# Redistribution of the row-maximum matmuls over the pieces of a slot and their interleaving with the query projection in a two-layer cross-attention kernel

A Trainium2 kernel in raw Bass, reviewed for correctness before it was run.

## The reference

~~~python
import numpy as np
import jax
import jax.numpy as jnp
def _softmax(x, axis=-1):
    return jax.nn.softmax(x, axis=axis)
def _gelu(x):
    return jax.nn.gelu(x, approximate=True)
def _silu(x):
    return jax.nn.silu(x)
def _sigmoid(x):
    return jax.nn.sigmoid(x)
def _layernorm(x, axis=-1, eps=1e-05):
    m = jnp.mean(x, axis=axis, keepdims=True)
    v = jnp.var(x, axis=axis, keepdims=True)
    return (x - m) / jnp.sqrt(v + eps)
def _scatter_add(tgt, idx, src, axis=0):
    return tgt.at[idx].add(src)
def _segment_sum(src, seg, n):
    return jax.ops.segment_sum(src, seg, n)
kernel_name = 'mk_xattn_seq_d2_seqx_r4_cb2633'
def setup_inputs(seed: int=0):
    np.random.seed(seed)
    _w = jnp.asarray
    def _rec_inputs():
        import jax
        import jax.numpy as jnp
        _rk = jax.random.key(seed)
        x = 7.22e-05 + 1 * jax.random.normal(jax.random.fold_in(_rk, 1), (32, 112, 512), jnp.float32)
        _lenS = 112 - jax.random.randint(jax.random.fold_in(_rk, 7), (32,), 0, max(1, 112 // 4) + 1, jnp.int32)
        _lenS2 = 375 - jax.random.randint(jax.random.fold_in(_rk, 8), (32,), 0, max(1, 375 // 4) + 1, jnp.int32)
        _ctx_2048P = jax.random.normal(jax.random.fold_in(_rk, 11), (32, 16, 512), jnp.float32)
        _ctx_2048c = jax.random.dirichlet(jax.random.fold_in(_rk, 511), 0.3 * jnp.ones((16,), jnp.float32), (32, 375))
        _ctx_2048t = jnp.einsum('bsk,bkd->bsd', _ctx_2048c, _ctx_2048P)
        _ctx_2048t = _ctx_2048t * jax.lax.rsqrt(jnp.mean(jnp.square(_ctx_2048t)) + 1e-12) * 0.953939
        ctx_2048 = 4.13588e-05 + 0.999923 * (_ctx_2048t + 0.3 * jax.random.normal(jax.random.fold_in(_rk, 611), (32, 375, 512), jnp.float32))
        _validS = jnp.arange(112)[None, :] < _lenS[:, None]
        _validS2 = jnp.arange(375)[None, :] < _lenS2[:, None]
        _causal = jnp.tril(jnp.ones((112, 112), dtype=bool))
        mask_Bx1xSxS2_ff0 = jnp.where(jnp.ones((32, 1, 112, 375), dtype=bool), 0.0, -1000000000.0).astype(jnp.float32)
        return (x, ctx_2048, mask_Bx1xSxS2_ff0)
    x, ctx_2048, mask_Bx1xSxS2_ff0 = _rec_inputs()
    def _L0_xattn_setup():
        import jax, jax.numpy as jnp
        import numpy as np
        H = 512
        NH = 32
        KVH = 8
        HD = H // NH
        GROUPS = NH // KVH
        EPS = 1e-06
        B, L, S = (4, 256, 256)
        def _gqa_forward(hidden_state, encoder_hidden_state, encoder_attention_mask, Wq, bq, Wk, bk, Wv, bv, Wo, bo, gamma, beta):
            b, l, _ = hidden_state.shape
            s = encoder_hidden_state.shape[1]
            q = hidden_state @ Wq + bq
            k = encoder_hidden_state @ Wk + bk
            v = encoder_hidden_state @ Wv + bv
            q = q.reshape(b, l, KVH, GROUPS, HD).transpose(0, 2, 3, 1, 4)
            k = k.reshape(b, s, KVH, HD).transpose(0, 2, 1, 3)
            v = v.reshape(b, s, KVH, HD).transpose(0, 2, 1, 3)
            scale = 1.0 / jnp.sqrt(jnp.asarray(HD, q.dtype))
            scores = jnp.einsum('bkgld,bksd->bkgls', q, k) * scale
            scores = scores + encoder_attention_mask[:, :, None, :, :]
            attn = jax.nn.softmax(scores, axis=-1)
            out = jnp.einsum('bkgls,bksd->bkgld', attn, v)
            out = out.transpose(0, 3, 1, 2, 4).reshape(b, l, H)
            out = out @ Wo + bo
            x = out + hidden_state
            mu = jnp.mean(x, axis=-1, keepdims=True)
            var = jnp.var(x, axis=-1, keepdims=True)
            return (x - mu) * jax.lax.rsqrt(var + EPS) * gamma + beta
        key = jax.random.key(seed)
        ks = jax.random.split(key, 12)
        sd = 0.02
        return {'hidden_state': jax.random.normal(ks[0], (B, L, H), jnp.float32), 'encoder_hidden_state': jax.random.normal(ks[1], (B, S, H), jnp.float32), 'encoder_attention_mask': jnp.zeros((B, 1, L, S), jnp.float32), 'Wq': jax.random.normal(ks[2], (H, H), jnp.float32) * sd, 'bq': jnp.zeros((H,), jnp.float32), 'Wk': jax.random.normal(ks[3], (H, KVH * HD), jnp.float32) * sd, 'bk': jnp.zeros((KVH * HD,), jnp.float32), 'Wv': jax.random.normal(ks[4], (H, KVH * HD), jnp.float32) * sd, 'bv': jnp.zeros((KVH * HD,), jnp.float32), 'Wo': jax.random.normal(ks[5], (H, H), jnp.float32) * sd, 'bo': jnp.zeros((H,), jnp.float32), 'gamma': jnp.ones((H,), jnp.float32), 'beta': jnp.zeros((H,), jnp.float32)}
    _L0_xattn_all = _L0_xattn_setup()
    _L0_xattn_in = {k: v for k, v in _L0_xattn_all.items() if k in ('Wq', 'bq', 'Wk', 'bk', 'Wv', 'bv', 'Wo', 'bo', 'gamma', 'beta')}
    del _L0_xattn_all
    def _L1_xattn_setup():
        import jax, jax.numpy as jnp
        import numpy as np
        H = 512
        NH = 32
        KVH = 8
        HD = H // NH
        GROUPS = NH // KVH
        EPS = 1e-06
        B, L, S = (4, 256, 256)
        def _gqa_forward(hidden_state, encoder_hidden_state, encoder_attention_mask, Wq, bq, Wk, bk, Wv, bv, Wo, bo, gamma, beta):
            b, l, _ = hidden_state.shape
            s = encoder_hidden_state.shape[1]
            q = hidden_state @ Wq + bq
            k = encoder_hidden_state @ Wk + bk
            v = encoder_hidden_state @ Wv + bv
            q = q.reshape(b, l, KVH, GROUPS, HD).transpose(0, 2, 3, 1, 4)
            k = k.reshape(b, s, KVH, HD).transpose(0, 2, 1, 3)
            v = v.reshape(b, s, KVH, HD).transpose(0, 2, 1, 3)
            scale = 1.0 / jnp.sqrt(jnp.asarray(HD, q.dtype))
            scores = jnp.einsum('bkgld,bksd->bkgls', q, k) * scale
            scores = scores + encoder_attention_mask[:, :, None, :, :]
            attn = jax.nn.softmax(scores, axis=-1)
            out = jnp.einsum('bkgls,bksd->bkgld', attn, v)
            out = out.transpose(0, 3, 1, 2, 4).reshape(b, l, H)
            out = out @ Wo + bo
            x = out + hidden_state
            mu = jnp.mean(x, axis=-1, keepdims=True)
            var = jnp.var(x, axis=-1, keepdims=True)
            return (x - mu) * jax.lax.rsqrt(var + EPS) * gamma + beta
        key = jax.random.key(seed)
        ks = jax.random.split(key, 12)
        sd = 0.02
        return {'hidden_state': jax.random.normal(ks[0], (B, L, H), jnp.float32), 'encoder_hidden_state': jax.random.normal(ks[1], (B, S, H), jnp.float32), 'encoder_attention_mask': jnp.zeros((B, 1, L, S), jnp.float32), 'Wq': jax.random.normal(ks[2], (H, H), jnp.float32) * sd, 'bq': jnp.zeros((H,), jnp.float32), 'Wk': jax.random.normal(ks[3], (H, KVH * HD), jnp.float32) * sd, 'bk': jnp.zeros((KVH * HD,), jnp.float32), 'Wv': jax.random.normal(ks[4], (H, KVH * HD), jnp.float32) * sd, 'bv': jnp.zeros((KVH * HD,), jnp.float32), 'Wo': jax.random.normal(ks[5], (H, H), jnp.float32) * sd, 'bo': jnp.zeros((H,), jnp.float32), 'gamma': jnp.ones((H,), jnp.float32), 'beta': jnp.zeros((H,), jnp.float32)}
    _L1_xattn_all = _L1_xattn_setup()
    _L1_xattn_in = {k: v for k, v in _L1_xattn_all.items() if k in ('Wq', 'bq', 'Wk', 'bk', 'Wv', 'bv', 'Wo', 'bo', 'gamma', 'beta')}
    del _L1_xattn_all
    return {'x': x, 'ctx_2048': ctx_2048, 'mask_Bx1xSxS2_ff0': mask_Bx1xSxS2_ff0, 'L0_xattn_Wq': _L0_xattn_in['Wq'], 'L0_xattn_bq': _L0_xattn_in['bq'], 'L0_xattn_Wk': _L0_xattn_in['Wk'], 'L0_xattn_bk': _L0_xattn_in['bk'], 'L0_xattn_Wv': _L0_xattn_in['Wv'], 'L0_xattn_bv': _L0_xattn_in['bv'], 'L0_xattn_Wo': _L0_xattn_in['Wo'], 'L0_xattn_bo': _L0_xattn_in['bo'], 'L0_xattn_gamma': _L0_xattn_in['gamma'], 'L0_xattn_beta': _L0_xattn_in['beta'], 'L1_xattn_Wq': _L1_xattn_in['Wq'], 'L1_xattn_bq': _L1_xattn_in['bq'], 'L1_xattn_Wk': _L1_xattn_in['Wk'], 'L1_xattn_bk': _L1_xattn_in['bk'], 'L1_xattn_Wv': _L1_xattn_in['Wv'], 'L1_xattn_bv': _L1_xattn_in['bv'], 'L1_xattn_Wo': _L1_xattn_in['Wo'], 'L1_xattn_bo': _L1_xattn_in['bo'], 'L1_xattn_gamma': _L1_xattn_in['gamma'], 'L1_xattn_beta': _L1_xattn_in['beta']}
def reference(x, ctx_2048, mask_Bx1xSxS2_ff0, L0_xattn_Wq, L0_xattn_bq, L0_xattn_Wk, L0_xattn_bk, L0_xattn_Wv, L0_xattn_bv, L0_xattn_Wo, L0_xattn_bo, L0_xattn_gamma, L0_xattn_beta, L1_xattn_Wq, L1_xattn_bq, L1_xattn_Wk, L1_xattn_bk, L1_xattn_Wv, L1_xattn_bv, L1_xattn_Wo, L1_xattn_bo, L1_xattn_gamma, L1_xattn_beta):
    import jax
    import jax.numpy as jnp
    def _L0_xattn_ref(hidden_state, encoder_hidden_state, encoder_attention_mask, Wq, bq, Wk, bk, Wv, bv, Wo, bo, gamma, beta):
        import jax, jax.numpy as jnp
        import numpy as np
        H = 512
        NH = 32
        KVH = 8
        HD = H // NH
        GROUPS = NH // KVH
        EPS = 1e-06
        B, L, S = (4, 256, 256)
        def _gqa_forward(hidden_state, encoder_hidden_state, encoder_attention_mask, Wq, bq, Wk, bk, Wv, bv, Wo, bo, gamma, beta):
            b, l, _ = hidden_state.shape
            s = encoder_hidden_state.shape[1]
            q = hidden_state @ Wq + bq
            k = encoder_hidden_state @ Wk + bk
            v = encoder_hidden_state @ Wv + bv
            q = q.reshape(b, l, KVH, GROUPS, HD).transpose(0, 2, 3, 1, 4)
            k = k.reshape(b, s, KVH, HD).transpose(0, 2, 1, 3)
            v = v.reshape(b, s, KVH, HD).transpose(0, 2, 1, 3)
            scale = 1.0 / jnp.sqrt(jnp.asarray(HD, q.dtype))
            scores = jnp.einsum('bkgld,bksd->bkgls', q, k) * scale
            scores = scores + encoder_attention_mask[:, :, None, :, :]
            attn = jax.nn.softmax(scores, axis=-1)
            out = jnp.einsum('bkgls,bksd->bkgld', attn, v)
            out = out.transpose(0, 3, 1, 2, 4).reshape(b, l, H)
            out = out @ Wo + bo
            x = out + hidden_state
            mu = jnp.mean(x, axis=-1, keepdims=True)
            var = jnp.var(x, axis=-1, keepdims=True)
            return (x - mu) * jax.lax.rsqrt(var + EPS) * gamma + beta
        return _gqa_forward(hidden_state, encoder_hidden_state, encoder_attention_mask, Wq, bq, Wk, bk, Wv, bv, Wo, bo, gamma, beta)
    def _L1_xattn_ref(hidden_state, encoder_hidden_state, encoder_attention_mask, Wq, bq, Wk, bk, Wv, bv, Wo, bo, gamma, beta):
        import jax, jax.numpy as jnp
        import numpy as np
        H = 512
        NH = 32
        KVH = 8
        HD = H // NH
        GROUPS = NH // KVH
        EPS = 1e-06
        B, L, S = (4, 256, 256)
        def _gqa_forward(hidden_state, encoder_hidden_state, encoder_attention_mask, Wq, bq, Wk, bk, Wv, bv, Wo, bo, gamma, beta):
            b, l, _ = hidden_state.shape
            s = encoder_hidden_state.shape[1]
            q = hidden_state @ Wq + bq
            k = encoder_hidden_state @ Wk + bk
            v = encoder_hidden_state @ Wv + bv
            q = q.reshape(b, l, KVH, GROUPS, HD).transpose(0, 2, 3, 1, 4)
            k = k.reshape(b, s, KVH, HD).transpose(0, 2, 1, 3)
            v = v.reshape(b, s, KVH, HD).transpose(0, 2, 1, 3)
            scale = 1.0 / jnp.sqrt(jnp.asarray(HD, q.dtype))
            scores = jnp.einsum('bkgld,bksd->bkgls', q, k) * scale
            scores = scores + encoder_attention_mask[:, :, None, :, :]
            attn = jax.nn.softmax(scores, axis=-1)
            out = jnp.einsum('bkgls,bksd->bkgld', attn, v)
            out = out.transpose(0, 3, 1, 2, 4).reshape(b, l, H)
            out = out @ Wo + bo
            x = out + hidden_state
            mu = jnp.mean(x, axis=-1, keepdims=True)
            var = jnp.var(x, axis=-1, keepdims=True)
            return (x - mu) * jax.lax.rsqrt(var + EPS) * gamma + beta
        return _gqa_forward(hidden_state, encoder_hidden_state, encoder_attention_mask, Wq, bq, Wk, bk, Wv, bv, Wo, bo, gamma, beta)
    x = _L0_xattn_ref(x, ctx_2048, mask_Bx1xSxS2_ff0, L0_xattn_Wq, L0_xattn_bq, L0_xattn_Wk, L0_xattn_bk, L0_xattn_Wv, L0_xattn_bv, L0_xattn_Wo, L0_xattn_bo, L0_xattn_gamma, L0_xattn_beta)
    x = _L1_xattn_ref(x, ctx_2048, mask_Bx1xSxS2_ff0, L1_xattn_Wq, L1_xattn_bq, L1_xattn_Wk, L1_xattn_bk, L1_xattn_Wv, L1_xattn_bv, L1_xattn_Wo, L1_xattn_bo, L1_xattn_gamma, L1_xattn_beta)
    return x
_drawn_inputs = setup_inputs
def setup_inputs(seed=0):
    import zlib
    import numpy as np
    out = dict(_drawn_inputs(seed))
    spreads = {'L0_xattn_bq': (0.0, 0.8),
     'L0_xattn_bk': (0.0, 0.8),
     'L0_xattn_bv': (0.0, 0.1),
     'L0_xattn_bo': (0.0, 0.1),
     'L0_xattn_gamma': (1.0, 0.2),
     'L0_xattn_beta': (0.0, 0.1),
     'L1_xattn_bq': (0.0, 0.8),
     'L1_xattn_bk': (0.0, 0.8),
     'L1_xattn_bv': (0.0, 0.1),
     'L1_xattn_bo': (0.0, 0.1),
     'L1_xattn_gamma': (1.0, 0.2),
     'L1_xattn_beta': (0.0, 0.1)}
    factors = {'L0_xattn_Wq': 7.785, 'L0_xattn_Wk': 7.647, 'L1_xattn_Wq': 7.666, 'L1_xattn_Wk': 7.548}
    for name, (base, spread) in spreads.items():
        noise = np.random.default_rng([zlib.crc32(name.encode()), seed]).standard_normal(out[name].shape)
        drawn = base * np.exp(spread * noise) if base else spread * noise
        out[name] = jnp.asarray(drawn.astype(out[name].dtype))
    for name, factor in factors.items():
        out[name] = (out[name] * factor).astype(out[name].dtype)
    return out
~~~

## The kernel before

This version passed the check below.

Parts that the change does not touch are left out, as marked.

~~~python
import concourse.bass as bass
from concourse import mybir
from contextlib import ExitStack
F32 = mybir.dt.float32
BF16 = mybir.dt.bfloat16
U32 = mybir.dt.uint32
I32 = mybir.dt.int32
ALU = mybir.AluOpType
ACT = mybir.ActivationFunctionType
AX_X = mybir.AxisListType.X
B, S, S2, D = 32, 112, 375, 512
NH, NKV, HD = 32, 8, 16
NG = NH // NKV
LAYERS = 2
PAR = 2
P = 128
DC = D // P
KC = 3
KCS = S2 // KC
GL = NG * S
SCALE = float(HD) ** -0.5
EPS = 1e-6
LOWEST = -3.0e38
UNITS = LAYERS * B // PAR
PER = B // PAR
TERMS = [(0, 0), (0, 1), (1, 0), (1, 1), (0, 2), (2, 0)]
NT = len(TERMS)
KT = NT * HD
PARTS = 3
KM = KT + PARTS
MLOADS = 4
MROW = B * S * S2 // (MLOADS * KCS)
BLOADS = 4
BROW = B * S * S2 // (BLOADS * P)
assert MROW * MLOADS * KCS == B * S * S2 == BROW * BLOADS * P
PIECES = 12
HALF = PIECES // 2
PAIRS = NH // 2
PAIRS_AT = [2, 2, 1, 2, 0, 1, 1, 1, 2, 2, 1, 1]
PAIR0 = [sum(PAIRS_AT[:k]) for k in range(PIECES + 1)]
HH = NH // 2
NSTACK = 2 * NT
assert KCS * KC == S2 and PAIR0[-1] == PAIRS and KM <= P and PAIR0[7] >= PAIRS // 2
def units(p, i):
    main = i
    ahead = i + p
    post = i - 1 + p
    proj = i + 1
    stored = i - 1
    return main, ahead, post, proj, stored
def exists(p, i):
    return tuple(0 <= n < UNITS for n in units(p, i))
def layers(p, i):
    return tuple(0 if n < PER else 1 for n in units(p, i))
def starts_layer(p, i):
    return isinstance(i, int) and (p, i) == (0, PER - 1)
def first_values(p, i):
    return isinstance(i, int) and (p, i) == (1, -1)
def first_outputs(p, i):
    return isinstance(i, int) and (p, i) == (1, 0)
def need(eng, sem, value):
    if isinstance(value, int) and value <= 0:
        return
    eng.wait_ge(sem, value)
def piece(k):
    half, chunk, pair = k // HALF, (k % HALF) // 2, k % 2
    return chunk, [4 * half + 2 * pair + j for j in range(2)]
def cross_attention_two_layers(nc, xT_d, x_d, ctxT_d, mask_d, mflat_d, W, out):
    y_d = nc.dram_tensor("y_mid", (B, S, D), F32, kind="Internal").ap()
    yT_d = nc.dram_tensor("yT_mid", (B, P, DC * S), F32, kind="Internal").ap()
    mbits_d = mflat_d.rearrange("n p m -> (n p m)").rearrange("(n p m) -> n p m", n=BLOADS, p=P)
    with ExitStack() as ctx:
        def sb(name, shape, dt=F32):
            return ctx.enter_context(nc.sbuf_tensor(name, shape, dt))
        def ps(name, shape, dt=F32):
            return ctx.enter_context(nc.psum_tensor(name, shape, dt))
        def sem(name):
            return ctx.enter_context(nc.semaphore(name))
        def two(make, name, *a):
            return [make(f"{name}{n}", *a) for n in range(2)]
        wq = two(sb, "wq", [P, DC, NG, P])
        wk = two(sb, "wk", [P, DC, P])
        wv = two(sb, "wv", [P, DC, P])
        wo = two(sb, "wo", [P, NG, D])
        bq = two(sb, "bq", [P, NG])
        bqs = two(sb, "bqs", [P, NG])
        bk = two(sb, "bk", [P, 1])
        bv = two(sb, "bv", [KCS, P])
# ... lines 89 to 91 left out
        ident = sb("ident", [P, P])
        ident4 = sb("ident4", [S, NG, S])
        negident = sb("negident", [S, S], BF16)
        neghalf = sb("neghalf", [S, 1])
# ... lines 96 to 101 left out
        mflag = sb("mflag", [1, 1], I32)
        ctxT = two(sb, "ctxT", [P, DC, S2])
        xT = two(sb, "xT", [P, DC, S])
        xin = two(sb, "xin", [S, D])
        mask = two(sb, "mask", [S, S2])
# ... lines 107 to 135 left out
        y = two(sb, "y", [S, D])
        yT = sb("yT", [P, DC, S])
        sc = [ps(f"sc{h}", [P, 512]) for h in range(2)]
        ms = [ps(f"ms{h}", [P, 2, 512]) for h in range(2)]
# ... lines 140 to 158 left out
        v_ps = two(sem, "v_ps")
        q_ps = two(sem, "q_ps")
        o_ps = two(sem, "o_ps")
        t_ps = two(sem, "t_ps")
# ... lines 163 to 176 left out
        m_rows = [two(sem, f"m_rows{p}") for p in range(2)]
        ms_ps = two(sem, "ms_ps")
        m_masked = two(sem, "m_masked")
        max_done = two(sem, "max_done")
# ... lines 181 to 198 left out
        NK, NQ, NV, NW = 2, 2, 2, (4, 10)
        block = ctx.enter_context(nc.Block())
        @block.sync
        def _(sp):
# ... lines 203 to 215 left out
            def load_xT(p, n, layer):
                b, before = batch(p, n, layer), count(n)
                turned = count(16 * (n - PER) + 16) if layer == 1 else 0
                need(sp, q_ps[p], before)
                need(sp, yT_out[p], turned)
                src = xT_d if layer == 0 else yT_d
# ... lines 222 to 235 left out
            def store_yT(p, n):
                b, made = batch(p, n, 0), count(n + 1)
                sp.wait_ge(yT_ready[p], made)
                sp.dma_start(yT_d[b], yT[:, :, :].rearrange("p a b -> p (a b)")).then_inc(yT_out[p], 16)
            def stack_terms(p, h, dst, src, which, of=range(PARTS)):
                for t, parts in enumerate(TERMS):
                    if parts[which] not in of:
                        continue
                    sp.dma_start(dst[HD * t:HD * t + HD, 4 * h:4 * h + 4, :].rearrange("d g n -> d (g n)"),
# ... lines 245 to 249 left out
            def slot(p, i, has, lay):
                main, ahead, post, proj, stored = units(p, i)
                m_ok, a_ok, p_ok, j_ok, s_ok = has
                o = 1 - p
                more = not isinstance(ahead, int) or 0 <= ahead + 1 < UNITS
                if j_ok:
                    keys, queries = count(proj + 1), count(2 * proj + 2)
                if a_ok:
                    load_mask(o, ahead, lay[1])
                    stack_terms(o, 1, ks[o], kp[o], 1)
                if a_ok:
                    stack_terms(o, 1, qs[o], qp, 0)
                if m_ok:
                    max_rows(p, 1, count(2 * main + 2))
                if s_ok:
                    store_y(p, stored, lay[4])
                if more and not (isinstance(ahead, int) and ahead + 1 == 0):
                    after = lay[3] if not isinstance(ahead, int) else 0 if ahead + 1 < PER else 1
                    load_ctx(o, ahead + 1, after)
                    load_xT(o, ahead + 1, after)
                if m_ok:
                    load_x(p, main, lay[0])
                if j_ok:
                    sp.wait_ge(k_p3[p], keys)
                    stack_terms(p, 0, ks[p], kp[p], 1)
                    sp.wait_ge(q_p1[p], queries)
                    stack_terms(p, 0, qs[p], qp, 0, of=(0,))
                if a_ok:
                    max_rows(o, 0, count(2 * ahead + 1))
                if j_ok:
                    sp.wait_ge(q_p2[p], queries)
                    stack_terms(p, 0, qs[p], qp, 0, of=(1,))
                    sp.wait_ge(q_p3[p], queries)
                    stack_terms(p, 0, qs[p], qp, 0, of=(2,))
                if s_ok and lay[4] == 0:
                    store_yT(p, stored)
# ... lines 286 to 323 left out
        def _(pool):
# ... lines 325 to 333 left out
            nc.gpsimd.affine_select(out=ident4[:, :, :], in_=ident4[:, :, :], compare_op=ALU.not_equal, fill=1.0,
                                    base=0, pattern=[[0, NG], [-1, S]], channel_multiplier=1).then_inc(idd, 1)
            nc.gpsimd.affine_select(out=negident[:, :], in_=negident[:, :], compare_op=ALU.not_equal, fill=-1.0,
                                    base=0, pattern=[[-1, S]], channel_multiplier=1).then_inc(idd, 1)
            def slot(p, i, has, lay):
                main, ahead, post, proj, stored = units(p, i)
                m_ok, a_ok, p_ok, j_ok, s_ok = has
                o = 1 - p
                if first_outputs(p, i):
# ... lines 343 to 345 left out
                def max_parts(u, h, n, before):
                    cols = mx[u][:, HH * h:HH * h + HH]
                    done = 4 * (2 * n + h)
                    pool.wait_ge(max_done[u], PAIRS * n + PAIRS // 2 * (h + 1))
                    if before is not None:
                        pool.wait_ge(mt_ps[before[0]], before[1])
                    nc.gpsimd.tensor_tensor(mp[:, 0, :], cols, zero[:, :].to_broadcast([S, HH]), ALU.add).then_inc(m_part[u], 1)
# ... lines 353 to 359 left out
                def weighted(h):
# ... lines 361 to 364 left out
                    nc.gpsimd.tensor_tensor(on[:, cols], oc[:, cols], orec[:, cols], ALU.mult).then_inc(on_ready[o], 1)
                if m_ok:
                    max_parts(p, 1, main, (p, 2 * main + 1))
                if s_ok:
                    pool.wait_ge(ln[p], 3 * (stored + 1))
                    nc.gpsimd.tensor_tensor(rstd[:, :], veps[:, :], neghalf[:, :], ALU.pow).then_inc(rs_ready[p], 1)
                if p_ok:
                    pool.wait_ge(x_in[o], 16 * (post + 1))
                    if s_ok:
                        pool.wait_ge(o_evac[p], stored + 1)
                    nc.gpsimd.tensor_tensor(res[:, :], xin[o][:, :], bo[lay[2]][:, :], ALU.add).then_inc(res_ready[o], 1)
                if j_ok:
                    pool.wait_ge(k_p1[p], proj + 1)
                    nc.gpsimd.tensor_tensor(kr[:, :], kf[:, :], kp[p][:, 0, :], ALU.subtract).then_inc(k_r[p], 1)
                    pool.wait_ge(k_p2[p], proj + 1)
                    nc.gpsimd.tensor_tensor(kp[p][:, 2, :], kr[:, :], kp[p][:, 1, :], ALU.subtract).then_inc(k_p3[p], 1)
                if p_ok:
                    weighted(0)
                if a_ok:
                    max_parts(o, 0, ahead, (p, 2 * main + 2) if m_ok else None)
                if j_ok:
                    for h in range(2):
                        cols = slice(GL // 2 * h, GL // 2 * (h + 1))
                        pool.wait_ge(q_p1[p], 2 * proj + h + 1)
                        nc.gpsimd.tensor_tensor(qr[:, cols], qf[:, cols], qp[:, 0, cols], ALU.subtract)\
                          .then_inc(q_r[p], 1)
                if p_ok:
                    weighted(1)
                if j_ok:
                    for h in range(2):
                        cols = slice(GL // 2 * h, GL // 2 * (h + 1))
# ... lines 396 to 400 left out
        def _(act):
            def slot(p, i, has, lay):
                main, ahead, post, proj, stored = units(p, i)
                m_ok, a_ok, p_ok, j_ok, s_ok = has
                o = 1 - p
                if starts_layer(p, i):
                    act.wait_ge(w_in[1], 16 * NW[1])
                    act.wait_ge(consts, 3)
                def exp(k):
                    if not m_ok:
                        return
                    if k == 0 and p_ok:
                        act.wait_ge(pv_ps[o], 2 * post + 1)
                    if k == HALF and p_ok:
                        act.wait_ge(pv_ps[o], 2 * post + 2)
                    for j in range(2):
# ... lines 417 to 419 left out
                def pv_out(u, h, n, before):
                    act.wait_ge(pv_ps[u], 2 * n + h + 1)
                    if before is not None:
                        need(act, sum_in[1 - u], 32 * before)
                        need(act, o_in[1 - u], 32 * before)
# ... lines 425 to 429 left out
                def m_out(u, h, n, before):
                    act.wait_ge(mt_ps[u], 2 * n + h + 1)
                    if before is not None:
                        need(act, m_rows[before[0]][1 - h], 16 * before[1])
                    nc.scalar.copy(mT[:, :], job[0:PARTS * HH, 0:S]).then_inc(mt_evac[u], 1)
                for k in range(PIECES):
                    exp(k)
                    if k == 0 and p_ok:
                        pv_out(o, 1, post, post + o)
                    if k == 1 and p_ok:
                        outputs(o, 1, post)
                    if k == 4 and j_ok:
                        act.wait_ge(k_ps[p], proj + 1)
                        if a_ok:
                            act.wait_ge(k_r[o], ahead + 1)
                        if m_ok:
                            act.wait_ge(stack[p][0], 16 * NSTACK * (main + 1))
                            act.wait_ge(stack[p][1], 16 * NSTACK * (main + 1))
# ... lines 448 to 450 left out
                        nc.scalar.copy(kp[p][:, 0, :], kf[:, :]).then_inc(k_p1[p], 1)
                    if k == 3 and m_ok:
                        m_out(p, 1, main, (p, main + 1))
                    if k == 5 and j_ok:
                        act.wait_ge(k_r[p], proj + 1)
                        nc.scalar.copy(kp[p][:, 1, :], kr[:, :]).then_inc(k_p2[p], 1)
                    if k == 6 and s_ok and lay[4] == 0:
                        act.wait_ge(t_ps[p], stored + 1)
                        if not isinstance(stored, int) or 2 * stored + p > 0:
                            need(act, yT_out[o], 16 * (stored + p))
                        nc.scalar.copy(yT[:, :, :].rearrange("p a b -> p (a b)"), pv[:, 0:GL])\
                          .then_inc(yT_ready[p], 1)
                    if k == 6 and j_ok:
                        act.wait_ge(q_ps[p], proj + 1)
                        if a_ok:
                            act.wait_ge(q_r[o], 2 * (ahead + 1))
                            act.wait_ge(stack[o][0], 16 * NSTACK * (ahead + 1))
                            act.wait_ge(stack[o][1], 16 * NSTACK * (ahead + 1))
                        for c in range(NG):
                            nc.scalar.activation(qf[:, S * c:S * c + S], job[:, S * c:S * c + S], ACT.Identity,
                                                 bias=bqs[lay[3]][:, c:c + 1], scale=SCALE).then_inc(q_evac[p], 1)
                        for h in range(2):
                            cols = slice(GL // 2 * h, GL // 2 * (h + 1))
                            act.wait_ge(q_evac[p], NG * proj + 2 * h + 2)
                            nc.scalar.copy(qp[:, 0, cols], qf[:, cols]).then_inc(q_p1[p], 1)
                    if k == 7 and m_ok:
                        pv_out(p, 0, main, main + p if p_ok else None)
                    if k == 7 and a_ok:
                        m_out(o, 0, ahead, (p, main + 1) if m_ok else None)
                    if k == 9 and m_ok:
                        if p_ok:
                            act.wait_ge(on_ready[o], 2 * post + 2)
                        outputs(p, 0, main)
                    if k == 8 and j_ok:
                        for h in range(2):
                            cols = slice(GL // 2 * h, GL // 2 * (h + 1))
# ... lines 487 to 494 left out
        def _(dve):
            nc.vector.memset(warm[:, :], 0.0).then_inc(warm_set, 1)
            for p in range(PAR):
                nc.vector.memset(qs[p][:, :, :].bitcast(U32), 0)
                nc.vector.memset(ks[p][:, :, :], 1.0)
                last = nc.vector.memset(vs[p][:, :, :, :, 1], 1.0)
            last.then_inc(consts, 1)
            dve.wait_ge(w_q, 16 * NQ)
            nc.vector.tensor_scalar(bqs[0][:, :], bq[0][:, :], SCALE, None, ALU.mult).then_inc(consts, 1)
# ... lines 504 to 512 left out
            def slots(masked):
                def slot(p, i, has, lay):
                    main, ahead, post, proj, stored = units(p, i)
                    m_ok, a_ok, p_ok, j_ok, s_ok = has
                    o = 1 - p
                    if first_values(p, i):
# ... lines 519 to 521 left out
                    if starts_layer(p, i + 1):
                        dve.wait_ge(w_in[1], 16 * NW[1])
                        nc.vector.tensor_scalar(bqs[1][:, :], bq[1][:, :], SCALE, None, ALU.mult).then_inc(consts, 1)
                    def maximum(j):
                        dve.wait_ge(ms_ps[o], PAIRS * ahead + j + 1)
                        if masked:
                            nc.vector.tensor_tensor(scratch[:, :, :], ms[j % 2][0:S, :, 0:S2],
                                                    mask[o][:, :].unsqueeze(1).to_broadcast([S, 2, S2]), ALU.add)\
                              .then_inc(m_masked[o], 1)
                            dve.wait_ge(m_masked[o], PAIRS * ahead + j + 1)
                            nc.vector.tensor_reduce(mx[o][:, 2 * j:2 * j + 2], scratch[:, :, :], AX_X, ALU.max)\
                              .then_inc(max_done[o], 1)
                            dve.wait_ge(max_done[o], PAIRS * ahead + j + 1)
                        else:
                            nc.vector.tensor_reduce(mx[o][:, 2 * j:2 * j + 2], ms[j % 2][0:S, :, 0:S2], AX_X, ALU.max)\
                              .then_inc(max_done[o], 1)
                    def values():
                        dve.wait_ge(v_ps[o], ahead + 1)
                        if p_ok:
                            dve.wait_ge(pv_ps[o], 2 * (post + 1))
                        nc.vector.tensor_tensor(
# ... lines 543 to 551 left out
                        dve.wait_ge(o_ps[p], stored + 1)
                        dve.wait_ge(res_ready[p], stored + 1)
                        nc.vector.tensor_tensor(tsum[:, :], job[0:S, 0:D], res[:, :], ALU.add)\
                          .then_inc(o_evac[p], 1)
                    def statistics():
                        dve.wait_ge(o_evac[p], stored + 1)
                        nc.vector.bn_stats(stats[:, :], tsum[:, :]).then_inc(ln[p], 1)
                    def deviation():
                        dve.wait_ge(ln[p], 3 * stored + 1)
                        nc.vector.memset(pause[:, :], 0.0)
                        nc.vector.bn_aggr(mv[:, :], stats[:, :]).then_inc(ln[p], 1)
                        dve.wait_ge(ln[p], 3 * stored + 2)
                        nc.vector.tensor_scalar(veps[:, :], mv[:, 1:2], EPS, None, ALU.add).then_inc(ln[p], 1)
                    def centred():
                        nc.vector.scalar_tensor_tensor(out=zg[:, :], in0=tsum[:, :], scalar=mv[:, 0:1], in1=gamma[lay[4]][:, :],
                                                       op0=ALU.subtract, op1=ALU.mult).then_inc(zg_ready[p], 1)
                    def result_rows():
                        dve.wait_ge(rs_ready[p], stored + 1)
                        dve.wait_ge(zg_ready[p], stored + 1)
                        need(dve, y_out[p], 16 * stored)
                        if not isinstance(stored, int) or 0 < stored <= PER:
                            need(dve, t_ps[p], stored if lay[4] == 0 else PER)
                        nc.vector.scalar_tensor_tensor(out=y[p][:, :], in0=zg[:, :], scalar=rstd[:, 0:1], in1=beta[lay[4]][:, :],
                                                       op0=ALU.mult, op1=ALU.add).then_inc(y_ready[p], 1)
                    for k in range(PIECES):
                        if k == 0 and a_ok and masked:
                            dve.wait_ge(mask_in[o], 16 * (ahead + 1))
                        if k == 7 and a_ok and not masked:
                            dve.wait_ge(mask_in[o], 16 * (ahead + 1))
                        for step in range(max(PAIRS_AT[k], 1)):
                            if a_ok and step < PAIRS_AT[k]:
                                maximum(PAIR0[k] + step)
                            if k == 0 and step == 0 and s_ok:
                                residual()
                                statistics()
                                deviation()
                            if k == 2 and step == 0 and a_ok:
                                values()
                            if k == 4 and s_ok:
                                centred()
                                result_rows()
                            if k == 4 and p_ok:
                                reciprocal(0)
                            if k == 5 and p_ok:
                                reciprocal(1)
                            if k == 6 and p_ok:
                                reciprocal(2)
                            if k == 7 and p_ok:
                                reciprocal(3)
                return slot
            dve.wait_ge(flag_ok, 2)
            any_mask = dve.value_load(mflag[0:1, 0:1], min_val=0, max_val=1)
            with dve.If(any_mask == 0):
                run(dve, slots(False))
            with dve.Else():
                run(dve, slots(True))
        @block.tensor
        def _(pe):
            def slots(masked):
                def slot(p, i, has, lay):
                    main, ahead, post, proj, stored = units(p, i)
                    m_ok, a_ok, p_ok, j_ok, s_ok = has
                    o = 1 - p
                    if first_values(p, i):
                        pe.wait_ge(w_v, 16 * NV)
                    if first_outputs(p, i):
                        pe.wait_ge(w_in[0], 16 * NW[0])
                    if starts_layer(p, i):
                        pe.wait_ge(w_in[1], 16 * NW[1])
                    job_free = [(o_evac[p], stored + 1) if s_ok else (mt_evac[p], 2 * main + 1) if m_ok else None]
                    def take_job_bank():
                        if job_free[0] is not None:
                            pe.wait_ge(*job_free[0])
                    def scores(k):
                        chunk, groups = piece(k)
                        if k == 0 or k == HALF:
                            pe.wait_ge(m_rows[p][k // HALF], 16 * (main + 1))
                        rows = slice(KCS * chunk, KCS * chunk + KCS)
                        for j, g in enumerate(groups):
                            if k > 0:
                                pe.wait_ge(exp_done[p], 2 * (PIECES * main + k) + j - 1)
                            elif p_ok:
                                pe.wait_ge(exp_done[o], 2 * PIECES * (post + 1) + j - 1)
                            last = nc.tensor.matmul(sc[j][0:KCS, 0:GL], ks[p][0:KM, g, rows], qs[p][0:KM, g, :],
                                                    start=True, stop=not masked)
                            if masked:
                                last = nc.tensor.matmul(sc[j][0:KCS, 0:GL], mask[p][:, rows],
                                                        ident4[:, :, :].rearrange("p c l -> p (c l)"),
                                                        start=False, stop=True)
                            last.then_inc(sc_ps[p], 1)
                    def maximum(j):
                        if j % (PAIRS // 2) == 0:
                            pe.wait_ge(stack[o][2 * j // PAIRS], 16 * NSTACK * (ahead + 1))
                        if j >= 2:
                            pe.wait_ge(max_done[o], PAIRS * ahead + j - 1)
                        elif m_ok:
                            pe.wait_ge(max_done[p], PAIRS * main + PAIRS - 1 + j)
                        for n in range(2):
                            g, c = (2 * j + n) // NG, (2 * j + n) % NG
                            last = nc.tensor.matmul(ms[j % 2][0:S, n, 0:S2], qs[o][0:KT, g, S * c:S * c + S], ks[o][0:KT, g, :],
                                                    start=True, stop=True)
                        last.then_inc(ms_ps[o], 1)
                    def values(u, h, n):
                        if h == 1:
                            pe.wait_ge(pv_evac[u][0], n + 1)
                        else:
                            pe.wait_ge(v_ready[u], n + 1)
                            if s_ok and lay[4] == 0:
                                pe.wait_ge(yT_ready[p], stored + 1)
                            elif j_ok:
                                pe.wait_ge(k_evac[p], proj + 1)
                            elif p_ok:
                                pe.wait_ge(pv_evac[o][1], post + 1)
                        for chunk in range(KC):
                            pe.wait_ge(exp_done[u], 2 * (PIECES * n + HALF * h + 2 * chunk + 2))
                            for j in range(4):
                                last = nc.tensor.matmul(pv[32 * j:32 * j + 32, 0:GL],
                                                        vs[u][:, chunk, 4 * h + j, :, :].rearrange("s d two -> s (d two)"),
                                                        probs[0:KCS, HALF * h + 2 * chunk + j // 2, j % 2, :],
                                                        start=(chunk == 0), stop=(chunk == KC - 1))
                        last.then_inc(pv_ps[u], 1)
                    def max_columns(u, h, n):
                        take_job_bank()
                        pe.wait_ge(m_part[u], 4 * (2 * n + h + 1))
                        nc.tensor.matmul(job[:, 0:S], mwide[:, :], negident[:, :],
                                         start=True, stop=True).then_inc(mt_ps[u], 1)
                        job_free[0] = (mt_evac[u], 2 * n + h + 1)
                    def project_values(chunks):
                        if 0 in chunks:
                            take_job_bank()
                        for c in chunks:
                            for t in range(DC):
                                last = nc.tensor.matmul(job[0:KCS, P * c:P * c + P], ctxT[o][:, t, KCS * c:KCS * c + KCS],
                                                        wv[lay[1]][:, t, :], start=(t == 0), stop=(t == DC - 1))
                        if KC - 1 in chunks:
                            last.then_inc(v_ps[o], 1)
                            job_free[0] = (v_ready[o], ahead + 1)
                    def project_keys(chunks):
                        if 0 in chunks:
                            if p_ok:
                                pe.wait_ge(pv_evac[o][1], post + 1)
                            pe.wait_ge(ctx_in[p], 16 * (proj + 1))
                        for t in chunks:
                            last = nc.tensor.matmul(pv[:, 0:S2], wk[lay[3]][:, t, :], ctxT[p][:, t, :],
                                                    start=(t == 0), stop=(t == DC - 1))
                        if DC - 1 in chunks:
                            last.then_inc(k_ps[p], 1)
                    def project_outputs(heads):
                        if 0 in heads:
                            take_job_bank()
                            pe.wait_ge(on_ready[o], 2 * post + 1)
                        if 2 in heads:
                            pe.wait_ge(on_ready[o], 2 * post + 2)
                        for c in heads:
                            last = nc.tensor.matmul(job[0:S, 0:D], on[:, S * c:S * c + S], wo[lay[2]][:, c, :],
                                                    start=(c == 0), stop=(c == NG - 1))
                        if NG - 1 in heads:
                            last.then_inc(o_ps[o], 1)
                            job_free[0] = (o_evac[o], post + 1)
                    def transpose_rows():
                        if j_ok:
                            pe.wait_ge(k_evac[p], proj + 1)
                        elif p_ok:
                            pe.wait_ge(pv_evac[o][1], post + 1)
                        pe.wait_ge(y_ready[p], stored + 1)
                        for t in range(DC):
                            last = nc.tensor.transpose(pv[:, S * t:S * t + S], y[p][:, P * t:P * t + P], ident[0:S, 0:S])
                        last.then_inc(t_ps[p], 1)
                    def project_queries(heads):
                        if 0 in heads:
                            take_job_bank()
                            pe.wait_ge(xT_in[p], 16 * (proj + 1))
                        for c in heads:
                            for t in range(DC):
                                last = nc.tensor.matmul(job[:, S * c:S * c + S], wq[lay[3]][:, t, c, :], xT[p][:, t, :],
                                                        start=(t == 0), stop=(t == DC - 1))
                        if NG - 1 in heads:
                            last.then_inc(q_ps[p], 1)
                            job_free[0] = (q_evac[p], NG * (proj + 1))
                    for k in range(PIECES):
                        pairs = iter(range(PAIR0[k], PAIR0[k + 1]) if a_ok else ())
                        def next_maximum():
                            for j in [j for _, j in zip(range(1), pairs)]:
                                maximum(j)
                        if m_ok:
                            scores(k)
                        next_maximum()
                        if k == 0 and p_ok:
                            values(o, 1, post)
                        if k == 1 and a_ok:
                            project_values((0, 1))
                        if k == 2 and a_ok:
                            project_values((2,))
                        if k == 3 and j_ok:
                            project_keys((0,))
                        if k == 3 and m_ok:
                            max_columns(p, 1, main)
                        if k == 4 and j_ok:
                            project_keys((1, 2, 3))
                        if k == 5 and j_ok:
                            project_queries((0, 1))
                        if k == 6 and s_ok and lay[4] == 0:
                            transpose_rows()
                        if k == 6 and j_ok:
                            project_queries((2, 3))
                        if k == 7 and m_ok:
                            values(p, 0, main)
                        if k == 7 and a_ok:
                            max_columns(o, 0, ahead)
                        if k >= 8 and p_ok:
                            project_outputs((k - 8,))
                        next_maximum()
                return slot
            pe.wait_ge(idd, 3)
            pe.wait_ge(w_k, 16 * NK)
            pe.wait_ge(w_q, 16 * NQ)
            slots(False)(*FIRST, exists(*FIRST), layers(*FIRST))
            pe.wait_ge(idd, 3)
            pe.wait_ge(flag_col, BLOADS + 1)
            nc.tensor.transpose(sc[0][0:1, 0:P], mcol[:, :], ident[:, :]).then_inc(flag_row, 1)
            pe.wait_ge(flag_ok, 2)
            any_mask = pe.value_load(mflag[0:1, 0:1], min_val=0, max_val=1)
            with pe.If(any_mask == 0):
                run(pe, slots(False), after=FIRST)
            with pe.Else():
                run(pe, slots(True), after=FIRST)
FIRST = (0, -1)
def run(eng, slot, after=None):
    def at(i):
        for p in range(PAR):
            if (p, i) != after:
                slot(p, i, exists(p, i), layers(p, i))
    def loop(first, end, layer):
        with eng.Fori(first, end) as i:
            for p in range(PAR):
                slot(p, i, (True,) * 5, (layer,) * 5)
    for i in range(-1, 2):
        at(i)
    loop(2, PER - 2, 0)
    for i in range(PER - 2, PER + 2):
        at(i)
    loop(PER + 2, UNITS - 2, 1)
    for i in range(UNITS - 2, UNITS + 2):
        at(i)
def kernel(**inputs):
    import numpy as np
# ... lines 798 to 801 left out
    def put(name, a):
        a = np.ascontiguousarray(a)
        arrays["in_" + name] = a
        return nc.dram_tensor("in_" + name, a.shape, mybir.dt.from_np(a.dtype), kind="ExternalInput").ap()
    x = np.asarray(inputs["x"])
    c = np.asarray(inputs["ctx_2048"])
    m = np.asarray(inputs["mask_Bx1xSxS2_ff0"])
    xT_d = put("xT", x.reshape(B, S, DC, P).transpose(0, 3, 2, 1).reshape(B, P, DC * S))
    x_d = put("x", x)
    ctxT_d = put("ctxT", c.reshape(B, S2, DC, P).transpose(0, 3, 2, 1).reshape(B, P, DC * S2))
    mask_d = put("mask", m.reshape(B, S, S2))
    mflat_d = put("mask_bits", m.reshape(MLOADS, KCS, MROW).view(np.uint32))
    W = []
    for L in range(LAYERS):
        w = {k: np.asarray(inputs[f"L{L}_xattn_{k}"])
             for k in ("Wq", "bq", "Wk", "bk", "Wv", "bv", "Wo", "bo", "gamma", "beta")}
        W.append({
            "Wq": put(f"Wq{L}", w["Wq"].reshape(DC, P, 2, 4, NG, HD).transpose(1, 0, 4, 2, 5, 3).reshape(P, DC * D)),
            "Wk": put(f"Wk{L}", w["Wk"].reshape(DC, P, 2, 4, HD).transpose(1, 0, 2, 4, 3).reshape(P, DC * P)),
            "Wv": put(f"Wv{L}", w["Wv"].reshape(DC, P, P).transpose(1, 0, 2).reshape(P, DC * P)),
            "Wo": put(f"Wo{L}", w["Wo"].reshape(NKV, NG, HD, D).transpose(0, 2, 1, 3).reshape(P, NG * D)),
            "bq": put(f"bq{L}", w["bq"].reshape(2, 4, NG, HD).transpose(0, 3, 1, 2).reshape(P, NG)),
            "bk": put(f"bk{L}", w["bk"].reshape(2, 4, HD).transpose(0, 2, 1).reshape(P, 1)),
            "bv": put(f"bv{L}", w["bv"].reshape(1, P)),
# ... lines 826 to 829 left out
    out = nc.dram_tensor("out", (B, S, D), F32, kind="ExternalOutput").ap()
# ... lines 831 to 834 left out
~~~

## The change

The change moves row-maximum pairs out of pieces 1 and 3 into pieces 5 and 6, where the tensor engine also projects the queries. Inside `project_queries` each maximum pair is split into its two matmuls, which are placed between query matmuls so that the tensor engine has independent work while the vector engine drains the `ms` banks. The vector engine follows the same table. Its four reciprocals are limited to the first step of a piece because pieces 5 and 6 now have two steps.

~~~diff
--- before.py
+++ after.py
@@ -35,9 +35,9 @@
 assert MROW * MLOADS * KCS == B * S * S2 == BROW * BLOADS * P
 PIECES = 12
 HALF = PIECES // 2
 PAIRS = NH // 2
-PAIRS_AT = [2, 2, 1, 2, 0, 1, 1, 1, 2, 2, 1, 1]
+PAIRS_AT = [2, 1, 1, 1, 0, 2, 2, 1, 2, 2, 1, 1]
 PAIR0 = [sum(PAIRS_AT[:k]) for k in range(PIECES + 1)]
 HH = NH // 2
 NSTACK = 2 * NT
 assert KCS * KC == S2 and PAIR0[-1] == PAIRS and KM <= P and PAIR0[7] >= PAIRS // 2
@@ -589,15 +589,15 @@
                                 values()
                             if k == 4 and s_ok:
                                 centred()
                                 result_rows()
-                            if k == 4 and p_ok:
+                            if k == 4 and step == 0 and p_ok:
                                 reciprocal(0)
-                            if k == 5 and p_ok:
+                            if k == 5 and step == 0 and p_ok:
                                 reciprocal(1)
-                            if k == 6 and p_ok:
+                            if k == 6 and step == 0 and p_ok:
                                 reciprocal(2)
-                            if k == 7 and p_ok:
+                            if k == 7 and step == 0 and p_ok:
                                 reciprocal(3)
                 return slot
             dve.wait_ge(flag_ok, 2)
             any_mask = dve.value_load(mflag[0:1, 0:1], min_val=0, max_val=1)
@@ -638,20 +638,21 @@
                                 last = nc.tensor.matmul(sc[j][0:KCS, 0:GL], mask[p][:, rows],
                                                         ident4[:, :, :].rearrange("p c l -> p (c l)"),
                                                         start=False, stop=True)
                             last.then_inc(sc_ps[p], 1)
-                    def maximum(j):
-                        if j % (PAIRS // 2) == 0:
+                    def maximum(j, of=(0, 1)):
+                        if 0 in of and j % (PAIRS // 2) == 0:
                             pe.wait_ge(stack[o][2 * j // PAIRS], 16 * NSTACK * (ahead + 1))
-                        if j >= 2:
+                        if 0 in of and j >= 2:
                             pe.wait_ge(max_done[o], PAIRS * ahead + j - 1)
-                        elif m_ok:
+                        elif 0 in of and m_ok:
                             pe.wait_ge(max_done[p], PAIRS * main + PAIRS - 1 + j)
-                        for n in range(2):
+                        for n in of:
                             g, c = (2 * j + n) // NG, (2 * j + n) % NG
                             last = nc.tensor.matmul(ms[j % 2][0:S, n, 0:S2], qs[o][0:KT, g, S * c:S * c + S], ks[o][0:KT, g, :],
                                                     start=True, stop=True)
-                        last.then_inc(ms_ps[o], 1)
+                        if 1 in of:
+                            last.then_inc(ms_ps[o], 1)
                     def values(u, h, n):
                         if h == 1:
                             pe.wait_ge(pv_evac[u][0], n + 1)
                         else:
@@ -716,27 +717,32 @@
                         pe.wait_ge(y_ready[p], stored + 1)
                         for t in range(DC):
                             last = nc.tensor.transpose(pv[:, S * t:S * t + S], y[p][:, P * t:P * t + P], ident[0:S, 0:S])
                         last.then_inc(t_ps[p], 1)
-                    def project_queries(heads):
+                    def project_queries(heads, maxima):
                         if 0 in heads:
                             take_job_bank()
                             pe.wait_ge(xT_in[p], 16 * (proj + 1))
                         for c in heads:
                             for t in range(DC):
                                 last = nc.tensor.matmul(job[:, S * c:S * c + S], wq[lay[3]][:, t, c, :], xT[p][:, t, :],
                                                         start=(t == 0), stop=(t == DC - 1))
+                                n = DC * (c - heads[0]) + t
+                                if n == 2 * DC - 1 and NG - 1 in heads:
+                                    last.then_inc(q_ps[p], 1)
+                                if n % 2 == 0 and n // 4 < len(maxima):
+                                    maximum(maxima[n // 4], (n % 4 // 2,))
                         if NG - 1 in heads:
-                            last.then_inc(q_ps[p], 1)
                             job_free[0] = (q_evac[p], NG * (proj + 1))
                     for k in range(PIECES):
                         pairs = iter(range(PAIR0[k], PAIR0[k + 1]) if a_ok else ())
                         def next_maximum():
                             for j in [j for _, j in zip(range(1), pairs)]:
                                 maximum(j)
                         if m_ok:
                             scores(k)
-                        next_maximum()
+                        if k not in (5, 6) or not j_ok:
+                            next_maximum()
                         if k == 0 and p_ok:
                             values(o, 1, post)
                         if k == 1 and a_ok:
                             project_values((0, 1))
@@ -748,13 +754,13 @@
                             max_columns(p, 1, main)
                         if k == 4 and j_ok:
                             project_keys((1, 2, 3))
                         if k == 5 and j_ok:
-                            project_queries((0, 1))
+                            project_queries((0, 1), list(pairs))
                         if k == 6 and s_ok and lay[4] == 0:
                             transpose_rows()
                         if k == 6 and j_ok:
-                            project_queries((2, 3))
+                            project_queries((2, 3), list(pairs))
                         if k == 7 and m_ok:
                             values(p, 0, main)
                         if k == 7 and a_ok:
                             max_columns(o, 0, ahead)
~~~

## The check

The check is the build for the chip, then a run in the instruction-level simulator with its race detector on. The run must end, and the outputs must be finite and agree with the reference within bounds. The ways it can end:

A. it passes
B. a data race: two accesses to the same memory (SBUF, PSUM or DRAM) that nothing orders, a PSUM bank conflict among them
C. a semaphore race: a wait that different increments can meet, or an increment or clear that is not ordered with a wait and can change what the wait sees
D. deadlock or hang: instructions wait on each other for ever, whether the build finds the cycle, the simulator stops, or the run times out
E. NaN or inf turns up in an output or on the way
F. wrong values: finite, but they differ from the reference by more than the check allows
G. a read of memory that was never written or still holds another tile's data, or an access out of bounds
H. the build refuses the kernel: no space, an operand or instruction that the hardware rules do not allow, or a check of the builder such as low-precision accumulation
I. the chip stops the program with an error

## The review, before the run

**Table and counts.** The new `PAIRS_AT` sums to 16 and gives `PAIR0` = 0,2,3,4,5,5,7,9,10,12,14,15,16. `PAIR0[7]` is still 9, so the assertion holds and pairs 9 to 15 keep their pieces. Both engines walk j in ascending order.

**Interleaving.** For either pair of heads, `n = DC * (c - heads[0]) + t` runs from 0 to 7.
- n=0 and n=2 issue halves 0 and 1 of `maxima[0]`; n=4 and n=6 do the same for `maxima[1]`.
- Pieces 5 and 6 therefore emit pairs 5,6 and 7,8, each half once.
- `list(pairs)` empties the iterator, so the trailing `next_maximum()` emits nothing.
- In slot (0,31), where `j_ok` is false and `a_ok` is true, the two `next_maximum()` calls emit both pairs.
- With `a_ok` false the list is empty.

`ms_ps` gets one increment per pair, 16 per slot, always on half 1. `q_ps` is incremented once, at n=7 with heads (2,3), on the last query matmul. `maximum` has its own `last`, and n=7 is odd, so nothing is interleaved between that matmul and its increment.

**PSUM.** For `j >= 2`, `ms[j % 2]` is rewritten only after `pe.wait_ge(max_done[o], PAIRS * ahead + j - 1)`, which precedes half 0. Half 1 follows on the same in-order engine. The open accumulation in `job` is interrupted only by matmuls into `ms` banks, so no start flag clears its written-bits; the PSUM page of the Trainium skill confines that clear to the output's own bank. ACT reads `job` only after `q_ps`, and the next writer goes through `take_job_bank`.

**Operands of the maxima.** Pair 8 is the first of half 1 and still waits on `stack[o][1]`, in its half 0. Pairs 5 to 7 now read `qs[o]` and `ks[o]` half 0 later. The next term writes there come in the following slot after `k_p3`. That chain runs behind the ACT copy following `exp(5)`, so it follows these reads on PE. `max_rows(o, 0, ...)` writes rows from KT up, while the maxima read `0:KT`.

**Vector engine.** Pieces 5 and 6 run two steps, and `step == 0` keeps each reciprocal single. `centred()` and `result_rows()` have no guard, but `PAIRS_AT[4]` is 0, so they run once. `values()` is guarded and still follows PE's `project_values((2,))` without a cycle: DVE needs pair 3 first, which PE issues before it.

**New waits, the riskiest part.**
- PE pair 7 (piece 6) needs DVE pair 5, which follows `result_rows` and `reciprocal(0)`.
- PE pair 8 needs DVE pair 6, which follows `reciprocal(1)`.
- `result_rows` needs `rs_ready` (early on Pool), earlier `y_out`, and the previous `t_ps`. None needs PE piece 6 of this slot.
- The reciprocals consume sums that ACT sends at pieces 0 and 1 and in the slot before, long before PE piece 6. Their exact waits are in omitted lines.
- `transpose_rows` now precedes pairs 7 and 8. It needs `y_ready`, for which DVE needs only pairs 0 to 4.

**Pool.** `max_parts(o, 0, ahead, ...)` waits for 8 maxima, so for pair 7, now in PE piece 6. PE asks for `m_part` in piece 7, after issuing it. Pool waits for `q_p1` only after that, and pair 7 does not need `q_p1`. `weighted(0)` needs reciprocals 0 and 1, which DVE runs before pair 7.

**Buffers ordered indirectly.** `mx[o]` columns are rewritten only after PE has passed the `m_part` waits. The unmasked `mask_in` wait stays before pair 9, as before. `vs`, `tsum`, `rstd` and `job` keep explicit waits. Fewer maxima are complete by PE piece 3, but no visible wait relied on that.

**First slots.** FIRST has no `ahead`, so it passes an empty list. Slot (1,-1) has `m_ok` false; pairs 0 and 1 skip the bank wait as before, and `job_free` comes from `v_ready`.

**Numerics.** Operands and accumulation order per output are unchanged.

The place that deserves the least trust is the new PE dependence on DVE pairs 5 and 6, because the reciprocals' waits are not visible.

A 92%, B 2%, C 1%, D 3%, E 0.5%, F 0.5%, G 0.5%, H 0.5%, I 0%

Forecast: A

## The result

The version passed the check. It also gave the right result on a Trainium2 chip.

## An earlier try

An earlier version of this change failed with a data race:

~~~text
RaceCondition: Single-core race (core 0)
WRITE(orec) without proper synchronization with prior op WRITE(orec) which is DVE instruction #58, but this WRITE is only synchronized with DVE instructions through #55.
Prior Instruction I-4514 : DVE Reciprocal out=[dt.float32@orec_set+112:[[448, 128], [1, 112]]] in=[dt.float32@osum_set+112:[[448, 128], [1, 112]]]  update:S[o_rec0]++1
Current Instruction I-4517 : DVE Reciprocal out=[dt.float32@orec_set+112:[[448, 128], [1, 112]]] in=[dt.float32@osum_set+112:[[448, 128], [1, 112]]]  update:S[o_rec0]++1
~~~

From that version to this one:

~~~diff
--- before.py
+++ after.py
@@ -584,25 +584,25 @@
                             if k == 0 and step == 0 and s_ok:
                                 residual()
                                 statistics()
                                 deviation()
                             if k == 2 and step == 0 and a_ok:
                                 values()
                             if k == 4 and s_ok:
                                 centred()
                                 result_rows()
-                            if k == 4 and p_ok:
+                            if k == 4 and step == 0 and p_ok:
                                 reciprocal(0)
-                            if k == 5 and p_ok:
+                            if k == 5 and step == 0 and p_ok:
                                 reciprocal(1)
-                            if k == 6 and p_ok:
+                            if k == 6 and step == 0 and p_ok:
                                 reciprocal(2)
-                            if k == 7 and p_ok:
+                            if k == 7 and step == 0 and p_ok:
                                 reciprocal(3)
                 return slot
             dve.wait_ge(flag_ok, 2)
             any_mask = dve.value_load(mflag[0:1, 0:1], min_val=0, max_val=1)
             with dve.If(any_mask == 0):
                 run(dve, slots(False))
             with dve.Else():
                 run(dve, slots(True))
         @block.tensor
~~~

## Which parts matter

Each of these was run through the same check:

- the change without its part at lines 39 to 39 (from `PAIRS_AT = [2, 2, 1, 2, 0, 1, 1, 1, 2, 2, 1, 1]`) of the kernel before: passed the check
- the change without its part at lines 653 to 653 (from `last.then_inc(ms_ps[o], 1)`) of the kernel before: failed with a data race ("PsumBankConflict: PSUM bank conflict (core 0): DVE READ(ms1) and the earlier PE WRITE(ms1) both use PSUM bank 5, partitions 0-31, and nothing orders them: the earlier instruction is PE instruction #52 and engine DVE is only synchronized with PE instructions through #49. Two engines may not access one 2048-byte PSUM bank within the same 32-partition quadrant at the same time, reads included and whether or not their bytes overlap (here partitions 0-111 on PE and 0-111 on DVE): the bank is one single-ported RAM per partition and the hardware does not arbitr")

## Why

Three places carry the risk: the vector engine's second step, the split `ms_ps` increment, and the later PE waits.

**Reciprocals.** The new `PAIRS_AT` gives pieces 5 and 6 two pairs each. The loop `for step in range(max(PAIRS_AT[k], 1))` therefore runs twice there, where the old entries 1 and 1 gave one trip. Each reciprocal now has `step == 0` in its condition, so it is emitted once per slot.

The earlier try lacked only those guards and failed with a data race. Both writes in its report have the pattern `orec_set+112:[[448, 128], [1, 112]]`. With S = 112 and a row of 448, that is column block 1, so it is `reciprocal(1)` emitted twice in piece 5. The report says the second write "is only synchronized with DVE instructions through #55", while the first is #58. Both also carry `update:S[o_rec0]++1`, so piece 5 would also have raised the counter once too often. By the same table `reciprocal(2)` would have doubled in piece 6. The guards on pieces 4 and 7 change nothing here, since each of those has one step. `centred()` and `result_rows()` stay single only because `PAIRS_AT[4]` is below 2 (it is 0).

**`ms_ps`.** DVE reads `ms[j % 2]` after `dve.wait_ge(ms_ps[o], PAIRS * ahead + j + 1)`. That wait is right only if each pair increments once, after its second matmul. `if 1 in of:` does this when halves 0 and 1 are separate calls.

With this line left out of the change, the check failed with a PsumBankConflict between DVE READ(ms1) and PE WRITE(ms1). Half 0 would then increment too, and DVE could start reading before half 1 was written. The buffer named agrees with pair 5, the first interleaved pair, since 5 % 2 is 1. With the line in place there are 16 increments per slot, one per pair.

**Bank reuse.** `if 0 in of and j >= 2:` places the `max_done` wait before half 0. Half 1 follows it on the same in-order engine. A wait guarding only half 1 would let half 0 overwrite a bank still being read (not run).

**The open group in `job`.** A maximum falls between two query matmuls of one accumulation. Its `start=True` goes to `ms`, and the PSUM page of the Trainium skill limits the clearing of written-bits to the output's own bank. The partial query sums therefore survive. `q_ps` is raised at n = 7, the last query matmul of heads (2, 3), and no maximum follows an odd n.

**Progress.** In code order, DVE runs pairs 0 to 4, `result_rows` and `reciprocal(0)`, pair 5, `reciprocal(1)`, pair 6, pair 7, `reciprocal(2)`, pair 8. PE issues `transpose_rows`, which needs `y_ready`, then pair 7, which waits for DVE pair 5, then pair 8, which waits for DVE pair 6. Each thing awaited precedes its waiter's pair on DVE, so no cycle is visible. The run ended, which agrees.

**The table.** The change with the old `PAIRS_AT` also passed. The split and interleaving therefore hold with one pair in each of pieces 5 and 6 as well; the new table is what makes the reciprocal guards necessary.

**Not settled.** The waits inside `reciprocal` are in lines left out, so its margin rests on the pass. The drawn mask is all zeros, so the `masked` branch was presumably built but not executed; its behaviour under the new table is not run. No timing is shown, so any gain in speed is open.

## On a chip

The version also gave the right result on a Trainium2 chip, so little is left open for these inputs. The PSUM page of the Trainium skill says colliding reads can return wrong data near the edge of an overlap even without the error, so a run without an error does not by itself show that no accesses collided; the ordering rests on the code and the race detector more than on one correct chip run. Inputs with a nonzero mask were not shown on either.

## The review in hindsight

The review forecast A and was right. Two counted steps decided it: "`ms_ps` gets one increment per pair, 16 per slot, always on half 1", and "Pieces 5 and 6 run two steps, and `step == 0` keeps each reciprocal single". These are the two places where the printed failures occur once the line or the guards are missing. It also noted that `centred()` and `result_rows()` have no guard and run once because `PAIRS_AT[4]` is 0.

It put the least trust in the PE dependence on DVE pairs 5 and 6 because the reciprocals' waits are left out. That doubt was fair and the run closed it for the inputs that were run.

One small gap is that, apart from the unmasked `mask_in` wait, it did not separate the branches. The drawn mask is all zeros, which `setup_inputs` shows, so the check says little about the `masked` path. This did not affect the forecast.

## What to carry to other kernels

When a schedule table changes, look at every loop whose trip count comes from it and check each statement in the body that must run once per piece. In the earlier try a second trip repeated a write and its semaphore increment. When an operation is split into parts that complete in order on one engine, as these matmuls do, check that the wait for the buffer stands before the first part and that the completion increment comes once, on the last part; if the reader's threshold is unchanged, an increment on every part can release it into a bank still being written. Parts that can complete out of order, such as DMAs on different queues, need each completion counted or otherwise waited for.
